# A change to a kernel

A Trainium2 kernel in Tile. Each change is traced through the code before it is run; then its result is given, and at the end why.

## The inputs

From the reference program:

~~~python
kernel_name = 'mk_gnn_ffn_d1_gnn_r8_c108a9'
~~~

The reference program's inputs, by name, type and shape:

~~~text
x: float32 [6250, 256]
src: int32 [206250]
dst: int32 [206250]
L0_gnn_W_heads: float32 [8, 64, 256]
L0_gnn_b_heads: float32 [8, 64]
L0_gnn_a_heads: float32 [8, 128]
L0_gnn_g_heads: float32 [8, 64]
L0_gnn_beta_heads: float32 [8, 64]
L0_gnn_W_out: float32 [256, 512]
L0_gnn_b_out: float32 [256]
L0_gnn_a_out: float32 [512]
L0_gnn_g_out: float32 [256]
L0_gnn_beta_out: float32 [256]
L0_ffn_router_w: float32 [8, 256]
L0_ffn_w1: float32 [8, 256, 256]
L0_ffn_b1: float32 [8, 256]
L0_ffn_w2: float32 [8, 256, 256]
L0_ffn_b2: float32 [8, 256]
~~~

## The kernel

This version passes the check below. Parts that the changes do not touch are left out, as marked.

~~~python
from contextlib import ExitStack
import concourse.bass as bass
import concourse.tile as tile
from concourse import mybir
from concourse._compat import with_exitstack
from concourse.masks import make_identity
F32 = mybir.dt.float32
BF16 = mybir.dt.bfloat16
F16 = mybir.dt.float16
I32 = mybir.dt.int32
AF = mybir.ActivationFunctionType
OP = mybir.AluOpType
AX = mybir.AxisListType
P = 128
ALPHA = 0.2
EPS = 1e-5
TILES = 35
GT = 5
PITCH = 36
CHUNK = 15
RUN = 72
KC = 5
def bcast(ap, parts=P):
    return bass.AP(tensor=ap.tensor, offset=ap.offset, ap=[[0, parts], *[list(x) for x in ap.ap]])
@with_exitstack
def kernel_body(ctx: ExitStack, tc: tile.TileContext, x, src, dst, w_heads, b_heads, a_heads,
# ... lines 27 to 29 left out
    N, F = x.shape
    E = src.shape[0]
    H, D = b_heads.shape
    HD = H * D
    R1 = HD + H
    R2 = F + 1
    NE = w1.shape[0]
    KF = F // P
    KH = HD // P
    NB = -(-N // P)
    LAST = N - (NB - 1) * P
    EP = 125
    EC = E // EP
    assert EP * EC == E
    CAP = TILES * P
    PIT = PITCH * P
    SLOTS = NB * PIT + E + RUN
    W = CHUNK * KC
    SEGS = EC // W
    assert SEGS * W == EC and 2 * NB <= P and RUN <= (PITCH - TILES) * P
    CB = 7
    assert NB % CB == 0
    tiles = [TILES] * NB
    mean_tiles = (E - N) * LAST // N + LAST
    tiles[NB - 1] = min(TILES, -(-(mean_tiles + 256) // (P * GT)) * GT)
    RBL = 3
    NCH = -(-NB // RBL)
    ZROW = NB * P
    dram = ctx.enter_context(tc.tile_pool(name="dram", bufs=1, space=bass.MemoryType.DRAM))
    srt = dram.tile([2 * SLOTS, 1], F16, name="srt")
    srow = dram.tile([NB * PIT], BF16, name="srow")
    tab1 = dram.tile([NB * P + 1, R1], F32, name="tab1")
# ... lines 62 to 76 stand in the diff
    nc.gpsimd.iota(iota_e, pattern=[[1, NE]], base=0, channel_multiplier=0, allow_small_or_imprecise_dtypes=True)
    zero = const.tile([1, R1], F32, name="zero")
    nc.vector.memset(zero, 0.0)
    nc.sync.dma_start(tab1[ZROW:, :], zero)
    nc.sync.dma_start(tab2[ZROW:, :], zero[:, :R2])
    dst_idx = [const.tile([P, RBL * PITCH], I32, name=f"dst_idx{c}") for c in range(NCH)]
    sloc = [const.tile([P, RBL * PITCH], F32, name=f"sloc{c}") for c in range(NCH)]
    over_i = const.tile([1, 1], I32, name="over_i")
    s1 = const.tile([P, NB, H], F32, name="s1")
    s2 = const.tile([P, NB, 1], F32, name="s2")
    sel1 = const.tile([P, NB, 3, H], BF16, name="sel1")
    sel2 = const.tile([P, NB, 3, 1], BF16, name="sel2")
    def pieces(pool, to, of, k):
        left = pool.tile([P, NB, k], F32, name=f"left{k}")
        nc.vector.tensor_copy(to[:, :, 0, :], of)
        nc.vector.tensor_sub(left, of, to[:, :, 0, :])
        nc.vector.tensor_copy(to[:, :, 1, :], left)
# ... lines 94 to 99 stand in the diff
    nc.sync.dma_start(src_i, src.rearrange("(p c) -> p c", p=EP))
    dst_i = sp.tile([EP, EC], I32, name="dst_i")
    nc.scalar.dma_start(dst_i, dst.rearrange("(p c) -> p c", p=EP))
    none = sp.tile([P, NB * PITCH], F16, name="none")
    nc.gpsimd.memset(none, 0.0)
    for i in range(2):
        nc.sync.dma_start(srt[i * SLOTS:i * SLOTS + NB * PIT, :].rearrange("(p c) k -> p (c k)", p=P), none)
    block_no = sp.tile([EP, NB, W], F16, name="block_no")
    nc.gpsimd.iota(block_no, pattern=[[1, NB], [0, W]], base=0, channel_multiplier=0,
                   allow_small_or_imprecise_dtypes=True)
    place_no = sp.tile([EP, RUN, W], F16, name="place_no")
    nc.gpsimd.iota(place_no, pattern=[[1, RUN], [0, W]], base=0, channel_multiplier=0,
                   allow_small_or_imprecise_dtypes=True)
    before = sp.tile([P, P], F16, name="before")
    nc.vector.tensor_scalar(before, iota_n, iota_p, None, op0=OP.is_gt)
    eye = sp.tile([P, P], F16, name="eye")
    nc.vector.tensor_copy(eye, ident)
    ones = sp.tile([P, P], F32, name="ones")
    nc.vector.memset(ones, 1.0)
    tmp = sp.tile([EP, EC], I32, name="tmp")
    tmp2 = sp.tile([EP, EC], I32, name="tmp2")
    dig = sp.tile([EP, EC], F16, name="dig")
    nc.vector.tensor_single_scalar(tmp, src_i, 7, op=OP.logical_shift_right)
    nc.vector.tensor_copy(dig, tmp)
    kept = sp.tile([EP, 2, EC], F16, name="kept")
    nc.vector.tensor_scalar(tmp, src_i, P - 1, 3, op0=OP.bitwise_and, op1=OP.logical_shift_left)
    nc.vector.tensor_single_scalar(tmp2, dst_i, 10, op=OP.logical_shift_right)
    nc.vector.scalar_tensor_tensor(kept[:, 0, :], tmp, 8.0, tmp2, op0=OP.add, op1=OP.add)
# ... lines 128 to 133 left out
    for d in range(1, CHUNK):
        same = sw.tile([EP, SEGS, CHUNK - 1, KC], F16, name="same")
        nc.vector.tensor_tensor(same[:, :, d - 1:, :], digs[:, :, d:, :], digs[:, :, :CHUNK - d, :], op=OP.is_equal)
# ... lines 137 to 139 left out
    nc.vector.tensor_single_scalar(start, iota_p, float(NB), op=OP.is_ge)
    nc.vector.tensor_scalar_mul(start, start, float(SLOTS - NB * PIT))
    nc.vector.scalar_tensor_tensor(start, iota_p, float(PIT), start, op0=OP.mult, op1=OP.add)
# ... lines 143 to 145 left out
    def batches(n, of):
        return [(i, min(i + of, n)) for i in range(0, n, of)]
    for g in range(SEGS):
        cols = slice(g * W, (g + 1) * W)
        here = sw.tile([EP, NB, W], F16, name="here", bufs=1)
        for lo, hi in batches(NB, 25):
            nc.vector.tensor_tensor(here[:, lo:hi], dig[:, None, cols].to_broadcast([EP, hi - lo, W]),
                                    block_no[:, lo:hi], op=OP.is_equal)
        up_ps = bank("ps", "up_ps")
# ... lines 155 to 161 left out
        pos = bank("pt", "pos")
        for lo, hi in batches(NB, 10):
            mine = sw.tile([EP, 10, W], F16, name="mine", bufs=3)
            nc.vector.tensor_mul(
                mine[:, :hi - lo].rearrange("p b (j k) -> p b j k", j=CHUNK),
                here[:, lo:hi].rearrange("p b (j k) -> p b j k", j=CHUNK),
                up[:EP, lo:hi, None, :].to_broadcast([EP, hi - lo, CHUNK, KC]))
            for b in range(lo, hi):
                nc.tensor.matmul(pos[:EP, :W], eye[:EP, :EP], mine[:, b - lo, :], start=(b == 0), stop=(b == NB - 1))
        place = sw.tile([EP, W], F16, name="place")
        nc.vector.tensor_add(place, pos[:EP, :W], left[:, cols])
        slot = sw.tile([EP, RUN, W], F16, name="slot")
        for r0, r1 in batches(RUN, 36):
            nc.vector.tensor_tensor(slot[:, r0:r1], place[:, None, :].to_broadcast([EP, r1 - r0, W]),
                                    place_no[:, r0:r1], op=OP.is_equal)
        what = sw.tile([EP, B2, W], F16, name="what")
        for i in range(2):
            for lo, hi in batches(NB, 25):
                nc.vector.tensor_mul(what[:, i * NB + lo:i * NB + hi], here[:, lo:hi],
                                     kept[:, i, None, cols].to_broadcast([EP, hi - lo, W]))
        c0 = g * KC
        nc.vector.tensor_tensor_scan(end[:B2, 1 + c0:1 + c0 + KC], count[:B2, c0:c0 + KC], count[:B2, c0:c0 + KC],
                                     initial=end[:B2, c0:c0 + 1], op0=OP.add, op1=OP.max)
        to = sw.tile([P, KC], I32, name="to")
        nc.vector.tensor_copy(to[:B2], end[:B2, c0:c0 + KC])
        for k in range(KC):
            run_ps = bank("acc", "run_ps")
# ... lines 189 to 191 left out
            run = sw.tile([P, RUN], F16, name="run", bufs=4)
            nc.scalar.copy(run[:B2], run_ps[:B2, :RUN])
            nc.gpsimd.indirect_dma_start(
                out=srt, out_offset=bass.IndirectOffsetOnAxis(ap=to[:B2, k:k + 1], axis=0),
                in_=run[:B2], in_offset=None)
    most = sp.tile([P, 2], F32, name="most")
    nc.vector.tensor_reduce(most[:NB, :1], count[:NB], axis=AX.X, op=OP.max)
# ... lines 199 to 201 left out
    nc.vector.tensor_single_scalar(room, iota_p, float(NB - 1), op=OP.is_ge)
    nc.vector.tensor_scalar(room, room, float((tiles[NB - 1] - TILES) * P), float(CAP), op0=OP.mult, op1=OP.add)
    nc.vector.tensor_tensor(most[:NB, 1:], most[:NB, 1:], room[:NB], op=OP.is_gt)
    over_ps = bank("pt", "over_ps")
    nc.tensor.matmul(over_ps[:, :2], ones[:NB, :], most[:NB, :], start=True, stop=True)
    over = sp.tile([P, 1], F32, name="over")
    nc.vector.tensor_reduce(over, over_ps[:, :2], axis=AX.X, op=OP.max)
# ... lines 209 to 211 left out
    nc.vector.tensor_scalar(good, over, -1.0, 1.0, op0=OP.mult, op1=OP.add)
    with ExitStack() as hs:
        hp = hs.enter_context(tc.tile_pool(name="h_c", bufs=1))
        hw = hs.enter_context(tc.tile_pool(name="h_w", bufs=2))
        C1 = HD + 2 * H
        wt = hp.tile([P, KF, C1], F32, name="wt")
        nc.scalar.dma_start(wt[:, :, :HD], w_heads.rearrange("(k p) n -> p k n", p=P))
        bias = hp.tile([P, C1], F32, name="bias")
        nc.scalar.dma_start(bias[:, :HD], bcast(b_heads.rearrange("h d -> (h d)")))
        pr = hp.tile([P, H, D], F32, name="pr")
        for i, part in enumerate((a_heads[:, D:], a_heads[:, :D])):
            av = hp.tile([P, H, D], F32, name=f"a_{i}")
            nc.scalar.dma_start(av, bcast(part))
            to = slice(HD + i * H, HD + (i + 1) * H)
            for of in [wt[:, k, :] for k in range(KF)] + [bias]:
                nc.vector.tensor_mul(pr, of[:, :HD].rearrange("p (h d) -> p h d", h=H), av)
                nc.vector.tensor_reduce(of[:, to], pr, axis=AX.X, op=OP.add)
# ... lines 229 to 231 left out
        nc.vector.tensor_copy(rest, bias[:1, :])
# ... lines 233 to 239 left out
        for c0 in range(0, NB, CB):
            xc = hw.tile([P, CB, F], F32, name="xc")
            full = min(CB, N // P - c0)
            if full < CB:
                nc.gpsimd.memset(xc[:, full, :], 0.0)
                nc.sync.dma_start(xc[:LAST, full, :], x[(NB - 1) * P:, :])
            nc.sync.dma_start(xc[:, :full, :], x[c0 * P:(c0 + full) * P, :].rearrange("(b p) f -> p b f", p=P))
            st = hw.tile([P, CB, nc.vector.BN_STATS_DIM], F32, name="st")
            mv = hw.tile([P, CB, 2], F32, name="mv")
            for i in range(CB):
                nc.vector.bn_stats(st[:, i, :], xc[:, i, :])
# ... lines 251 to 256 left out
            nc.vector.scalar_tensor_tensor(shift, mv[:, :, 0], -1.0, rstd, op0=OP.mult, op1=OP.mult)
            for i in range(CB):
                b = c0 + i
                xn = hw.tile([P, F], F32, name="xn")
                nc.scalar.activation(xn, xc[:, i, :], AF.Identity, scale=rstd[:, i:i + 1], bias=shift[:, i:i + 1])
                pt = bank("pt", "pt")
                for k in range(KF):
                    nc.tensor.transpose(pt[:, k * P:(k + 1) * P], xn[:, k * P:(k + 1) * P], ident)
                xt = hw.tile([P, KF, P], F32, name="xt")
                nc.scalar.copy(xt.rearrange("p k n -> p (k n)"), pt[:, :F])
                ph = bank("acc", "ph")
                pk = bank("ps", "pk")
                nc.tensor.matmul(ph, ones3, b3[:, :HD], start=True, stop=False)
                for k in range(KF):
                    nc.tensor.matmul(ph, xt[:, k, :], wt[:, k, :HD], start=False, stop=(k == KF - 1))
                nc.tensor.matmul(pk[:, :2 * H], ones3, b3[:, HD:], start=True, stop=False)
                for k in range(KF):
                    nc.tensor.matmul(pk[:, :2 * H], xt[:, k, :], wt[:, k, HD:], start=False, stop=(k == KF - 1))
                row = hw.tile([P, R1], F32, name="row")
                nc.scalar.copy(row[:, :HD], ph)
                nc.scalar.copy(row[:, HD:], pk[:, :H])
                nc.scalar.copy(s1[:, b, :], pk[:, H:2 * H])
                nc.sync.dma_start(tab1[b * P:(b + 1) * P, :], row)
        nc.sync.dma_start(ssrc1.rearrange("(b p) h -> p b h", p=P), s1)
        pieces(hp, sel1, s1, H)
    for c in range(NCH):
        n = min(RBL, NB - c * RBL) * PITCH
        t0 = c * RBL * PIT
        got = sw.tile([P, 2, P], F16, name="got")
        for i in range(2):
            nc.sync.dma_start(got[:n, i, :], srt[i * SLOTS + t0:i * SLOTS + t0 + n * P, :].rearrange(
                "(t p) k -> t (p k)", p=P))
        num = sw.tile([P, P], I32, name="num")
        nc.vector.tensor_scalar_mul(num[:n], got[:n, 0, :], good[:n])
        own = sw.tile([P, P], I32, name="own")
        nc.vector.tensor_single_scalar(own[:n], num[:n], 3, op=OP.logical_shift_right)
        lf = sw.tile([P, P], F32, name="lf")
        nc.vector.tensor_scalar_add(lf[:n], own[:n], -1.0)
        lb = sw.tile([P, P], BF16, name="lb")
        nc.vector.tensor_copy(lb[:n], lf[:n])
        nc.sync.dma_start(srow[t0:t0 + n * P].rearrange("(t p) -> t p", p=P), lb[:n])
        nc.vector.tensor_single_scalar(num[:n], num[:n], 7, op=OP.bitwise_and)
        df = sw.tile([P, P], F32, name="df")
        nc.vector.scalar_tensor_tensor(df[:n], num[:n], 1024.0, got[:n, 1, :], op0=OP.mult, op1=OP.add)
        void = sw.tile([P, P], F32, name="void")
        nc.vector.tensor_single_scalar(void[:n], lf[:n], 0.0, op=OP.is_lt)
        nc.vector.scalar_tensor_tensor(df[:n], void[:n], float(2 * ZROW), df[:n], op0=OP.mult, op1=OP.add)
        nc.vector.tensor_scalar_min(df[:n], df[:n], float(ZROW))
        pe = bank("pt", "pe")
        nc.tensor.transpose(pe[:, :n], df[:n, :], ident[:n, :n])
        nc.tensor.transpose(pe[:, P:P + n], lf[:n, :], ident[:n, :n])
        nc.vector.tensor_copy(dst_idx[c][:, :n], pe[:, :n])
# ... lines 309 to 386 stand in the diff
        gd = es.enter_context(tc.tile_pool(name=f"any_d{layer}", bufs=1, space=bass.MemoryType.DRAM))
        gc = es.enter_context(tc.tile_pool(name=f"any_c{layer}", bufs=1))
        gw = es.enter_context(tc.tile_pool(name=f"any_w{layer}", bufs=1))
        sums = gd.tile([rows + P, width], F32, name=f"sums{layer}")
        zeros = gc.tile([P, width], F32, name="zeros")
        nc.vector.memset(zeros, 0.0)
        for b in range(NB + 1):
            nc.sync.dma_start(sums[b * P:(b + 1) * P, :], zeros)
        lower = gc.tile([P, P], F32, name="lower")
        nc.vector.tensor_scalar(lower, iota_n, iota_p, None, op0=OP.is_lt)
        with tc.For_i(0, EC, 1) as i:
            si = gw.tile([EP, 1], I32, name="si")
            nc.sync.dma_start(si, src.rearrange("(p c) -> p c", p=EP)[:, bass.ds(i, 1)])
            di = gw.tile([EP, 1], I32, name="di")
            nc.sync.dma_start(di, dst.rearrange("(p c) -> p c", p=EP)[:, bass.ds(i, 1)])
            gt = gw.tile([EP, row], F32, name="gt_any")
            nc.gpsimd.indirect_dma_start(out=gt, out_offset=None, in_=table,
                                         in_offset=bass.IndirectOffsetOnAxis(ap=di, axis=0))
            sg = gw.tile([EP, k], F32, name="sg")
            nc.gpsimd.indirect_dma_start(out=sg, out_offset=None, in_=ssrc,
                                         in_offset=bass.IndirectOffsetOnAxis(ap=si, axis=0))
            nc.vector.tensor_add(sg, sg, gt[:, width:])
            ee = gw.tile([EP, k], F32, name="ee_any")
            edge_weights(gw, ee, sg)
            hv = gt[:, :width].rearrange("p (h d) -> p h d", h=k)
            nc.vector.tensor_mul(hv, hv, ee[:, :, None].to_broadcast([EP, k, width // k]))
# ... lines 413 to 416 left out
            pt = bank("pt", "pt_any")
            nc.tensor.transpose(pt[:, :EP], wide, ident[:EP, :EP])
            same = gw.tile([EP, EP], F32, name="same")
            nc.vector.tensor_scalar(same, pt[:EP, :EP], sf, None, op0=OP.is_equal)
# ... lines 421 to 423 left out
            nc.vector.tensor_reduce(many, prev, axis=AX.X, op=OP.max)
            to = gw.tile([EP, 1], F32, name="to")
            nc.vector.tensor_scalar(to, iota_p[:EP], float(rows), sf, op0=OP.add, op1=OP.subtract)
            nc.vector.scalar_tensor_tensor(to, to, many, sf, op0=OP.mult, op1=OP.add)
            ti = gw.tile([EP, 1], I32, name="ti")
            nc.vector.tensor_copy(ti, to)
            acc = bank("acc", "acc_any")
            nc.tensor.matmul(acc[:EP, :width], same, gt[:, :width], start=True, stop=True)
            old = gw.tile([EP, width], F32, name="old")
            nc.gpsimd.indirect_dma_start(out=old, out_offset=None, in_=sums,
                                         in_offset=bass.IndirectOffsetOnAxis(ap=ti, axis=0))
            nc.vector.tensor_add(old, old, acc[:EP, :width])
            nc.gpsimd.indirect_dma_start(out=sums, out_offset=bass.IndirectOffsetOnAxis(ap=ti, axis=0),
                                         in_=old, in_offset=None)
        return sums
    def middle(ms):
        mc = ms.enter_context(tc.tile_pool(name="mid_c", bufs=1))
        mw = ms.enter_context(tc.tile_pool(name="mid_w", bufs=2))
        C2 = F + 2
        gam = mc.tile([P, KH], F32, name="gam")
        bet = mc.tile([P, KH], F32, name="bet")
        with nc.allow_non_contiguous_dma(reason="a column of 128 features"):
            nc.scalar.dma_start(gam, g_heads.rearrange("h d -> (h d)").rearrange("(k p) -> p k", p=P))
            nc.scalar.dma_start(bet, beta_heads.rearrange("h d -> (h d)").rearrange("(k p) -> p k", p=P))
        wo = mc.tile([P, KH, C2], F32, name="wo")
        nc.scalar.dma_start(wo[:, :, :F], w_out.rearrange("(k p) n -> p k n", p=P))
        bo = mc.tile([P, C2], F32, name="bo")
        nc.scalar.dma_start(bo[:, :F], bcast(b_out))
        ao = mc.tile([P, 2, F], F32, name="ao")
        nc.scalar.dma_start(ao, bcast(a_out.rearrange("(s f) -> s f", s=2)))
        pr = mc.tile([P, F], F32, name="pr_m")
        for i in range(2):
            for of in [wo[:, k, :] for k in range(KH)] + [bo]:
                nc.vector.scalar_tensor_tensor(pr, of[:, :F], 1.0, ao[:, 1 - i, :], op0=OP.mult, op1=OP.mult,
# ... lines 458 to 464 stand in the diff
        def block_done(b, acc):
            av = acc.rearrange("p (h d) -> p h d", h=H)
            mean = mw.tile([P, H], F32, name="mean")
            nc.vector.tensor_reduce(mean, av, axis=AX.X, op=OP.add)
            nc.vector.tensor_scalar_mul(mean, mean, 1.0 / D)
            hc = mw.tile([P, H, D], F32, name="hc")
# ... lines 471 to 486 stand in the diff
                nc.scalar.activation(ht[:, k, :], pt[:, k * P:(k + 1) * P], AF.Relu, scale=gam[:, k:k + 1],
# ... lines 488 to 497 stand in the diff
            nc.vector.tensor_copy(s2[:, b, :], row[:, R2:])
        return block_done
    def tail(ts):
        BB = 4
        tp = ts.enter_context(tc.tile_pool(name="tok_c", bufs=1))
        tw = ts.enter_context(tc.tile_pool(name="tok_w", bufs=2))
        gam2 = tp.tile([P, F], F32, name="gam2")
        nc.scalar.dma_start(gam2, bcast(g_out))
        bet2 = tp.tile([P, F], F32, name="bet2")
        nc.scalar.dma_start(bet2, bcast(beta_out))
        rws = tp.tile([P, KF, NE], F32, name="rws")
        nc.scalar.dma_start(rws, router.rearrange("(k p) e -> p k e", p=P))
        w1s = tp.tile([P, NE, KF, F], F32, name="w1s")
        nc.scalar.dma_start(w1s, w1.rearrange("e (k p) n -> p e k n", p=P))
        b1s = tp.tile([P, NE, KF], F32, name="b1s")
        nc.scalar.dma_start(b1s, b1)
        b2s = tp.tile([NE, F], F32, name="b2s")
        nc.scalar.dma_start(b2s, b2)
        w2s = tp.tile([P, NE, KF, F], F32, name="w2s")
# ... lines 517 to 523 stand in the diff
                nc.vector.memset(xq[:, full, :], 0.0)
                nc.sync.dma_start(xq[:LAST, full, :], x[(NB - 1) * P:, :])
# ... lines 526 to 532 stand in the diff
            nc.vector.bn_aggr(m2, s6)
# ... lines 534 to 579 stand in the diff
                return tw.tile([P, BB, *dims], F32, name=name)[:, :nb]
            iota_b = iota_e[:, None, :].to_broadcast([P, nb, NE])
            red = scratch("red")
            nc.vector.tensor_reduce(red, logits, axis=AX.X, op=OP.max)
# ... lines 584 to 589 stand in the diff
            tops = []
            for i in range(2):
                top = scratch(f"top{i}")
                nc.vector.tensor_reduce(top, prob, axis=AX.X, op=OP.max)
                eq = scratch(f"eq{i}", NE)
                nc.vector.tensor_tensor(eq, prob, over_experts(top), op=OP.is_equal)
                nc.vector.scalar_tensor_tensor(eq, eq, -float(NE), iota_b, op0=OP.mult, op1=OP.add)
                lowest = scratch(f"lowest{i}")
                nc.vector.tensor_reduce(lowest, eq, axis=AX.X, op=OP.min)
                nc.vector.tensor_scalar_add(lowest, lowest, float(NE))
                one = scratch(f"one{i}", NE)
                nc.vector.tensor_tensor(one, iota_b, over_experts(lowest), op=OP.is_equal)
# ... lines 602 to 607 stand in the diff
            nc.vector.reciprocal(red, red)
# ... lines 609 to 674 stand in the diff
                nc.sync.dma_start(ssrc2.rearrange("(b p) h -> p b h", p=P), s2)
            sums = every_edge(es, 2, tab2, ssrc2, 1, F)
            done, more = tail(es)
            bw = es.enter_context(tc.tile_pool(name="back2", bufs=2))
# ... lines 679 to 685 stand in the diff
    import concourse.bacc as bacc
    from concourse.bass_utils import run_bass_kernel_spmd
    a = {k: np.asarray(v) for k, v in inputs.items()}
    H, D, F = a["L0_gnn_W_heads"].shape
    NE = a["L0_ffn_b1"].shape[0]
    laid = {
        "x": a["x"],
        "src": a["src"],
        "dst": a["dst"],
        "w_heads": a["L0_gnn_W_heads"].transpose(2, 0, 1).reshape(F, H * D),
        "b_heads": a["L0_gnn_b_heads"],
        "a_heads": a["L0_gnn_a_heads"],
        "g_heads": a["L0_gnn_g_heads"],
        "beta_heads": a["L0_gnn_beta_heads"],
        "w_out": a["L0_gnn_W_out"].T,
        "b_out": a["L0_gnn_b_out"],
        "a_out": a["L0_gnn_a_out"],
        "g_out": a["L0_gnn_g_out"],
        "beta_out": a["L0_gnn_beta_out"],
        "router": a["L0_ffn_router_w"].T,
        "w1": a["L0_ffn_w1"],
        "b1": a["L0_ffn_b1"].reshape(NE, F // P, P).transpose(2, 0, 1),
        "w2": a["L0_ffn_w2"],
        "b2": a["L0_ffn_b2"],
    }
    nc = bacc.Bacc("TRN2", target_bir_lowering=False, num_devices=1)
    arrays, args = {}, []
    for name, v in laid.items():
        v = np.ascontiguousarray(v)
        arrays[f"in_{name}_dram"] = v
        args.append(nc.dram_tensor(f"in_{name}_dram", v.shape, mybir.dt.from_np(v.dtype), kind="ExternalInput").ap())
    args.append(nc.dram_tensor("out_dram", a["x"].shape, F32, kind="ExternalOutput").ap())
# ... lines 718 to 721 left out
~~~

## The check

Each version is built for the chip and then run in the instruction-level simulator with its race detector on. The run must end, and the outputs must be finite and agree with the reference within bounds. A version can fail by a data race, a semaphore race, a deadlock, NaN or inf, wrong values, a read of memory that it has not written, or a refusal by the build. The simulator fills memory that was never written with NaN and refuses most reads of bytes that still belong to an earlier tile. Tile gives a tile its slot at its first write; tiles of one tag take their slots in the order in which the code first writes them, while other ready work may be reordered; a deadlock over slots is found when the kernel is built.

## Change 1, to the kernel above

~~~diff
--- before.py
+++ after.py
@@ -62,15 +62,17 @@
     ssrc1 = dram.tile([NB * P, H], F32, name="ssrc1")
     tab2 = dram.tile([NB * P + 1, R2], F32, name="tab2")
     const = ctx.enter_context(tc.tile_pool(name="const", bufs=1))
-    psum = ctx.enter_context(tc.tile_pool(name="psum", bufs=2, space=bass.MemoryType.PSUM))
+    banks = {}
+    def psum_of(stage, es, **bufs):
+        assert sum(bufs.values()) <= 8
+        banks["pool"] = es.enter_context(tc.tile_pool(name=f"psum_{stage}", bufs=1, space=bass.MemoryType.PSUM))
+        banks["bufs"] = bufs
     def bank(tag, name):
-        return psum.tile([P, 512], F32, tag=tag, name=name, bufs=1 if tag in ("ph", "iota") else 2)
+        return banks["pool"].tile([P, 512], F32, tag=tag, name=name, bufs=banks["bufs"][tag])
     ident = const.tile([P, P], F32, name="ident")
     make_identity(nc, ident)
     iota_n = const.tile([P, P], F32, name="iota_n")
     nc.gpsimd.iota(iota_n, pattern=[[1, P]], base=0, channel_multiplier=0, allow_small_or_imprecise_dtypes=True)
-    iota_ps = psum.tile([P, 512], F32, tag="iota", name="iota_ps", bufs=1)
-    nc.vector.tensor_copy(iota_ps[:, :P], iota_n)
     iota_p = const.tile([P, 1], F32, name="iota_p")
     nc.gpsimd.iota(iota_p, pattern=[[0, 1]], base=0, channel_multiplier=1, allow_small_or_imprecise_dtypes=True)
     iota_e = const.tile([P, NE], F32, name="iota_e")
@@ -94,6 +96,7 @@
         nc.vector.tensor_sub(left, left, to[:, :, 1, :])
         nc.vector.tensor_copy(to[:, :, 2, :], left)
     sort = ExitStack()
+    psum_of("sort", sort, acc=2, ps=2, pt=2, ph=1)
     sp = sort.enter_context(tc.tile_pool(name="sort", bufs=1))
     sw = sort.enter_context(tc.tile_pool(name="sort_w", bufs=2))
     src_i = sp.tile([EP, EC], I32, name="src_i")
@@ -309,78 +312,98 @@
         nc.vector.tensor_copy(sloc[c][:, :n], pe[:, P:P + n])
     sort.close()
     def edge_weights(pool, ee, sc):
-        lr = pool.tile(list(sc.shape), F32, name="lr")
+        lr = pool.tile(list(sc.shape), F32, name="lr", bufs=2)
         nc.vector.scalar_tensor_tensor(lr, sc, ALPHA, sc, op0=OP.mult, op1=OP.max)
         nc.scalar.activation(ee, lr, AF.Exp, scale=-1.0)
     def edges(es, layer, table, sel, k, width, block_done, more=None):
         row = width + k
-        eb = es.enter_context(tc.tile_pool(name=f"edge_b{layer}", bufs=6))
-        ew = es.enter_context(tc.tile_pool(name=f"edge_w{layer}", bufs=2))
-        state = {}
-        def first(b, g):
-            rb = eb.tile([P, GT * P], BF16, name="rb")
+        GB = 6 if k > 1 else 8
+        RB = 6
+        eb = es.enter_context(tc.tile_pool(name=f"edge_b{layer}", bufs=1))
+        if k > 1:
+            iota_ps = bank("iota", "iota_ps")
+            nc.vector.tensor_copy(iota_ps[:, :P], iota_n)
+        groups = [(b, g) for b in range(NB) for g in range(tiles[b] // GT)]
+        now = [{} for _ in groups]
+        accs = {}
+        def tile_of(n, name, shape, bufs, dtype=F32):
+            now[n][name] = eb.tile(shape, dtype, name=name, bufs=bufs)
+            return now[n][name]
+        def where(n):
+            b, g = groups[n]
+            return b, b // RBL, (b % RBL) * PITCH + g * GT
+        def sources(n):
+            b, g = groups[n]
             r0 = b * PIT + g * GT * P
-            nc.sync.dma_start(rb, bcast(srow[r0:r0 + GT * P]))
-            c, t0 = b // RBL, (b % RBL) * PITCH + g * GT
-            gt = ew.tile([P, GT, row], F32, name="gt", bufs=4)
+            nc.sync.dma_start(tile_of(n, "rb", [P, GT * P], RB, BF16), bcast(srow[r0:r0 + GT * P]))
+        def gather(n):
+            b, c, t0 = where(n)
+            gt = tile_of(n, "gt", [P, GT, row], GB)
             for j in range(GT):
                 nc.gpsimd.indirect_dma_start(
                     out=gt[:, j, :], out_offset=None, in_=table,
                     in_offset=bass.IndirectOffsetOnAxis(ap=dst_idx[c][:, t0 + j:t0 + j + 1], axis=0))
-            ot = ew.tile([P, GT * P], BF16, name="ot")
-            nc.vector.tensor_scalar(ot, rb, iota_p, None, op0=OP.is_equal)
-            ps = bank("ps", "ps")
+        def one_hot(n):
+            nc.vector.tensor_scalar(tile_of(n, "ot", [P, GT * P], 3, BF16), now[n]["rb"], iota_p, None, op0=OP.is_equal)
+        def source_sums(n):
+            ot = now[n]["ot"]
+            ps = now[n]["ps"] = bank("ps", "ps")
             for j in range(GT):
                 nc.tensor.matmul(ps[:, j * 3 * k:(j + 1) * 3 * k], ot[:, j * P:(j + 1) * P],
-                                 sel[:, b].rearrange("p t k -> p (t k)"), start=True, stop=True)
-            ssum = ps[:, 128:128 + GT * k].rearrange("p (j k) -> p j k", j=GT)
-            nc.vector.tensor_reduce(ssum, ps[:, :GT * 3 * k].rearrange("p (j t k) -> p j k t", j=GT, t=3), axis=AX.X,
-                                    op=OP.add)
-            sc = ew.tile([P, GT, k], F32, name="sc")
-            nc.vector.tensor_add(sc, ssum, gt[:, :, width:])
+                                 sel[:, groups[n][0]].rearrange("p t k -> p (t k)"), start=True, stop=True)
+        def weigh(n):
+            ssum = eb.tile([P, GT, k], F32, name="ssum", bufs=2)
+            nc.vector.tensor_reduce(ssum, now[n]["ps"][:, :GT * 3 * k].rearrange("p (j t k) -> p j k t", j=GT, t=3),
+                                    axis=AX.X, op=OP.add)
+            nc.vector.tensor_add(ssum, ssum, now[n]["gt"][:, :, width:])
             if k > 1:
-                ee = ps[:, 256:256 + GT * k].rearrange("p (j k) -> p j k", j=GT)
+                ee = now[n]["ee"] = bank("ee", "ee")[:, :GT * k].rearrange("p (j k) -> p j k", j=GT)
             else:
-                ee = ew.tile([P, GT, k], F32, name="ee")
-            edge_weights(ew, ee, sc)
-            hot = ew.tile([P, GT, P], F32, name="hot")
+                ee = tile_of(n, "ee", [P, GT, k], 3)
+            edge_weights(eb, ee, ssum)
+        def messages(n):
+            b, c, t0 = where(n)
+            gt, ee = now[n]["gt"], now[n]["ee"]
+            hot = tile_of(n, "hot", [P, GT, P], 3)
             sl = sloc[c][:, t0:t0 + GT]
             if k > 1:
                 nc.vector.tensor_tensor(hot, iota_ps[:, None, :P].to_broadcast([P, GT, P]),
                                         sl[:, :, None].to_broadcast([P, GT, P]), op=OP.is_equal)
-            else:
-                for j in range(GT):
-                    nc.vector.tensor_scalar(hot[:, j, :], iota_n, sl[:, j:j + 1], ee[:, j, :],
-                                            op0=OP.is_equal, op1=OP.mult)
-            return gt, ee, hot
-        def second(b, g, got):
-            gt, ee, hot = got
-            if g == 0:
-                state["acc"] = bank("acc", "acc")
-            acc = state["acc"]
-            if k > 1:
-                msg = ew.tile([P, GT, width], F32, name="msg")
+                msg = tile_of(n, "msg", [P, GT, width], 3)
                 nc.vector.tensor_mul(msg.rearrange("p j (h d) -> p j h d", h=k),
                                      gt[:, :, :width].rearrange("p j (h d) -> p j h d", h=k),
                                      ee[:, :, :, None].to_broadcast([P, GT, k, width // k]))
             else:
-                msg = gt
+                now[n]["msg"] = gt
+                for j in range(GT):
+                    nc.vector.tensor_scalar(hot[:, j, :], iota_n, sl[:, j:j + 1], ee[:, j, :],
+                                            op0=OP.is_equal, op1=OP.mult)
+        def add(n):
+            b, g = groups[n]
             last = tiles[b] // GT - 1
+            if g == 0:
+                accs[b] = bank("acc", "acc")
             for j in range(GT):
-                nc.tensor.matmul(acc[:, :width], hot[:, j, :], msg[:, j, :width], start=(g == 0 and j == 0),
-                                 stop=(g == last and j == GT - 1))
-            if g == last:
-                block_done(b, acc[:, :width])
-        pending = None
-        for b in range(NB):
-            for g in range(tiles[b] // GT):
-                got = first(b, g)
-                if pending is not None:
-                    second(*pending)
-                    if more:
-                        more()
-                pending = (b, g, got)
-        second(*pending)
+                nc.tensor.matmul(accs[b][:, :width], now[n]["hot"][:, j, :], now[n]["msg"][:, j, :width],
+                                 start=(g == 0 and j == 0), stop=(g == last and j == GT - 1))
+            now[n] = None
+            return b if g == last else None
+        stages = [(weigh, 2), (messages, 1), (source_sums, 4), (add, 0), (one_hot, 5), (sources, 5 + RB), (gather, GB)]
+        running = []
+        t = -5 - RB
+        with tc.manual_schedule():
+            while t < len(groups) or running or (more and more(len(groups))):
+                for stage, ahead in stages:
+                    if 0 <= t + ahead < len(groups):
+                        b = stage(t + ahead)
+                        if b is not None:
+                            running.append((t + 2, block_done(b, accs.pop(b)[:, :width])))
+                for of in list(running):
+                    if of[0] <= t and next(of[1], True):
+                        running.remove(of)
+                if more and t < len(groups):
+                    more()
+                t += 1
     def every_edge(es, layer, table, ssrc, k, width):
         row = width + k
         rows = NB * P
@@ -458,7 +481,7 @@
                                                accum_out=of[:, F + i:F + i + 1])
         ones_m = mc.tile([P, P], F32, name="ones_m")
         nc.vector.memset(ones_m, 1.0)
-        pw = bank("pt", "pw")
+        pw = bank("acc", "pw")
         for k in range(KH):
             nc.tensor.matmul(pw[:, :C2], ones_m, wo[:, k, :], start=(k == 0), stop=(k == KH - 1))
         nc.vector.tensor_sub(bo, bo, pw[:, :C2])
@@ -471,16 +494,20 @@
             nc.vector.tensor_sub(hc, av, mean[:, :, None].to_broadcast([P, H, D]))
             sq = mw.tile([P, H, D], F32, name="sq")
             nc.scalar.activation(sq, hc, AF.Square)
+            yield
             rs = mw.tile([P, H], F32, name="rs")
             nc.vector.tensor_reduce(rs, sq, axis=AX.X, op=OP.add)
             nc.vector.tensor_scalar(rs, rs, 1.0 / D, EPS, op0=OP.mult, op1=OP.add)
             nc.scalar.activation(rs, rs, AF.Sqrt)
+            yield
             nc.vector.reciprocal(rs, rs)
             nc.vector.tensor_mul(hc, hc, rs[:, :, None].to_broadcast([P, H, D]))
             hf = hc.rearrange("p h d -> p (h d)")
-            pt = bank("pt", "pt2")
+            pt = bank("mid", "pt2")
             for k in range(KH):
                 nc.tensor.transpose(pt[:, k * P:(k + 1) * P], hf[:, k * P:(k + 1) * P], ident)
+            yield
+            yield
             ht = mw.tile([P, KH, P], F32, name="ht")
             ex = mw.tile([P, KH, P], F32, name="ex")
             for k in range(KH):
@@ -488,10 +515,13 @@
                                      bias=bet[:, k:k + 1])
                 nc.scalar.activation(ex[:, k, :], pt[:, k * P:(k + 1) * P], AF.Exp, scale=gam[:, k:k + 1],
                                      bias=bet[:, k:k + 1])
+            yield
             nc.vector.scalar_tensor_tensor(ht, ex, 1.0, ht, op0=OP.min, op1=OP.add)
-            ph = bank("ph", "ph2")
+            ph = bank("mid", "ph2")
             for k in range(KH):
                 nc.tensor.matmul(ph[:, :C2], ht[:, k, :], wo[:, k, :], start=(k == 0), stop=(k == KH - 1))
+            yield
+            yield
             row = mw.tile([P, C2], F32, name="row2")
             nc.vector.tensor_add(row, ph[:, :C2], bo)
             nc.sync.dma_start(tab2[b * P:(b + 1) * P, :], row[:, :R2])
@@ -517,7 +547,7 @@
         for e in range(NE):
             nc.scalar.dma_start(w2s[:, e], w2[e].rearrange("(k p) n -> p k n", p=P))
         def load_x(c0):
-            xq = tw.tile([P, BB, F], F32, name="xq", bufs=3)
+            xq = tw.tile([P, BB, F], F32, name="xq", bufs=4)
             nb = min(BB, NB - c0)
             full = min(nb, N // P - c0)
             if full < nb:
@@ -526,7 +556,7 @@
             if full:
                 nc.sync.dma_start(xq[:, :full, :], x[c0 * P:(c0 + full) * P, :].rearrange("(b p) f -> p b f", p=P))
             return xq
-        def normed(to, of):
+        def scale_of(of):
             s6 = tw.tile([P, nc.vector.BN_STATS_DIM], F32, name="s6")
             m2 = tw.tile([P, 2], F32, name="m2")
             nc.vector.bn_stats(s6, of)
@@ -534,46 +564,62 @@
             r = tw.tile([P, 1], F32, name="r")
             nc.vector.tensor_scalar_add(r, m2[:, 1:], EPS)
             nc.scalar.activation(r, r, AF.Sqrt)
+            return m2, r
+        def normed(to, of, m2, r):
             nc.vector.reciprocal(r, r)
             nc.vector.tensor_scalar(to, of, m2[:, 0:1], r, op0=OP.subtract, op1=OP.mult)
-        state = {"next": load_x(0)}
+        state = {"next": load_x(0), "credit": 0.0}
         todo = []
         def block_done(b, acc):
             i = b % BB
             c0 = b - i
             nb = min(BB, NB - c0)
             if i == 0:
+                while len(todo) > 1:
+                    more(1)
                 state["x"] = state["next"]
                 if c0 + BB < NB:
                     state["next"] = load_x(c0 + BB)
-                state["tokt"] = tw.tile([P, KF, BB * P], F32, name="tokt")
-                state["logits"] = tw.tile([P, BB, NE], F32, name="logits")
+                state["tokt"] = tw.tile([P, KF, BB * P], F32, name="tokt", bufs=3)
+                state["logits"] = tw.tile([P, BB, NE], F32, name="logits", bufs=3)
             xq, tokt, logits = state["x"], state["tokt"], state["logits"]
+            xc = xq[:, i, :]
+            m2, r = scale_of(acc)
+            yield
             hb = tw.tile([P, F], F32, name="hb")
-            normed(hb, acc)
+            normed(hb, acc, m2, r)
             nc.vector.tensor_mul(hb, hb, gam2)
             nc.vector.tensor_add(hb, hb, bet2)
             ex = tw.tile([P, F], F32, name="ex2")
             nc.scalar.activation(ex, hb, AF.Exp)
+            yield
             nc.vector.tensor_scalar(ex, ex, 1.0, -1.0, op0=OP.min, op1=OP.add)
             nc.vector.scalar_tensor_tensor(ex, hb, 0.0, ex, op0=OP.max, op1=OP.add)
-            xc = xq[:, i, :]
             nc.vector.tensor_add(xc, xc, ex)
+            m2, r = scale_of(xc)
+            yield
             tok = tw.tile([P, F], F32, name="tok")
-            normed(tok, xc)
+            normed(tok, xc, m2, r)
             nc.vector.tensor_add(xc, xc, tok)
             pt = bank("pt", "pt3")
             for k in range(KF):
                 nc.tensor.transpose(pt[:, k * P:(k + 1) * P], tok[:, k * P:(k + 1) * P], ident)
+            yield
+            yield
             nc.scalar.copy(tokt[:, :, i * P:(i + 1) * P], pt[:, :F].rearrange("p (k n) -> p k n", k=KF))
+            yield
             pl = bank("pt", "pl")
             for k in range(KF):
                 nc.tensor.matmul(pl[:, :NE], tokt[:, k, i * P:(i + 1) * P], rws[:, k, :],
                                  start=(k == 0), stop=(k == KF - 1))
+            yield
+            yield
             nc.vector.tensor_copy(logits[:, i, :], pl[:, :NE])
             if i == nb - 1:
-                todo.append(experts(c0, nb, xq, tokt, routes(logits[:, :nb, :], nb)))
-        def routes(logits, nb):
+                comb = tw.tile([P, BB, NE], F32, name="comb", bufs=3)
+                yield from routes(logits[:, :nb, :], nb, comb[:, :nb])
+                todo.append(experts(c0, nb, xq, tokt, comb))
+        def routes(logits, nb, comb):
             def over_experts(v):
                 return v[:, :, None].to_broadcast([P, nb, NE])
             def scratch(name, *dims):
@@ -584,6 +630,7 @@
             nc.vector.tensor_sub(logits, logits, over_experts(red))
             prob = scratch("prob", NE)
             nc.scalar.activation(prob, logits, AF.Exp)
+            yield
             nc.vector.tensor_reduce(red, prob, axis=AX.X, op=OP.add)
             nc.vector.reciprocal(red, red)
             nc.vector.tensor_mul(prob, prob, over_experts(red))
@@ -602,6 +649,7 @@
                 if i == 0:
                     nc.vector.scalar_tensor_tensor(prob, one, -2.0, prob, op0=OP.mult, op1=OP.add)
                 tops.append((top, one))
+                yield
             (t0, o0), (t1, o1) = tops
             nc.vector.tensor_add(red, t0, t1)
             nc.vector.tensor_scalar_max(red, red, 1e-12)
@@ -609,66 +657,105 @@
             for t, o in tops:
                 nc.vector.tensor_mul(t, t, red)
                 nc.vector.tensor_mul(o, o, over_experts(t))
-            comb = tw.tile([P, BB, NE], F32, name="comb")
-            nc.vector.tensor_add(comb[:, :nb], o0, o1)
-            return comb
+            nc.vector.tensor_add(comb, o0, o1)
         def experts(c0, nb, xq, tokt, comb):
             W = nb * P
-            for i in range(nb):
-                pc = bank("ph", "pc")
-                nc.tensor.transpose(pc[:NE, :P], comb[:, i, :], ident)
-                ct = tw.tile([NE, P], F32, name="ct")
-                nc.vector.tensor_copy(ct, pc[:NE, :P])
-                pb2 = bank("iota", "pb2")
-                nc.tensor.matmul(pb2[:, :F], ct, b2s, start=True, stop=True)
-                nc.vector.tensor_add(xq[:, i, :], xq[:, i, :], pb2[:, :F])
-            yield True
-            for e in range(NE):
-                h1 = tw.tile([P, KF, BB * P], F32, name="h1")
-                for f in range(KF):
-                    ph = bank("pt", "ph3")
+            pairs = [(i, min(i + 2, nb)) for i in range(0, nb, 2)]
+            ct = tw.tile([NE, BB * P], F32, name="ct")
+            def combine():
+                pc = bank("ffn", "pc")
+                for i in range(nb):
+                    nc.tensor.transpose(pc[:NE, i * P:(i + 1) * P], comb[:, i, :], ident)
+                return lambda: nc.vector.tensor_copy(ct[:, :W], pc[:NE, :W])
+            def biases(lo, hi):
+                pb2 = bank("ffn", "pb2")
+                for i in range(lo, hi):
+                    nc.tensor.matmul(pb2[:, (i - lo) * F:(i - lo + 1) * F], ct[:, i * P:(i + 1) * P], b2s,
+                                     start=True, stop=True)
+                return lambda: nc.vector.tensor_add(
+                    xq[:, lo:hi, :], xq[:, lo:hi, :], pb2[:, :(hi - lo) * F].rearrange("p (i f) -> p i f", f=F))
+            def inner(e, f, h1):
+                ph = bank("ffn", "ph3")
+                for k in range(KF):
+                    nc.tensor.matmul(ph[:, :W], w1s[:, e, k, f * P:(f + 1) * P], tokt[:, k, :W],
+                                     start=(k == 0), stop=(k == KF - 1))
+                return lambda: nc.scalar.activation(h1[:, f, :W], ph[:, :W], AF.Gelu, bias=b1s[:, e, f:f + 1])
+            def outer(e, lo, hi, h1):
+                py = bank("ffn", "py")
+                for i in range(lo, hi):
                     for k in range(KF):
-                        nc.tensor.matmul(ph[:, :W], w1s[:, e, k, f * P:(f + 1) * P], tokt[:, k, :W],
-                                         start=(k == 0), stop=(k == KF - 1))
-                    nc.scalar.activation(h1[:, f, :W], ph[:, :W], AF.Gelu, bias=b1s[:, e, f:f + 1])
+                        nc.tensor.matmul(py[:, (i - lo) * F:(i - lo + 1) * F], h1[:, k, i * P:(i + 1) * P],
+                                         w2s[:, e, k, :], start=(k == 0), stop=(k == KF - 1))
+                def take():
+                    for i in range(lo, hi):
+                        nc.vector.scalar_tensor_tensor(xq[:, i, :], py[:, (i - lo) * F:(i - lo + 1) * F],
+                                                       comb[:, i, e:e + 1], xq[:, i, :], op0=OP.mult, op1=OP.add)
+                return take
+            def all_steps():
+                yield combine()
+                h1s = {}
+                for e in range(NE + 1):
+                    if e < NE:
+                        h1s[e] = tw.tile([P, KF, BB * P], F32, name="h1")
+                        for f in range(KF):
+                            yield inner(e, f, h1s[e])
+                    for lo, hi in pairs:
+                        if e == 0:
+                            yield biases(lo, hi)
+                        else:
+                            yield outer(e - 1, lo, hi, h1s[e - 1])
+            behind = []
+            todo_steps = all_steps()
+            while True:
+                if len(behind) > 1:
+                    behind.pop(0)()
+                take = next(todo_steps, None)
+                if take is None:
+                    break
+                behind.append(take)
                 yield True
-                for i in range(nb):
-                    py = bank(("ph", "iota")[i % 2], "py")
-                    for k in range(KF):
-                        nc.tensor.matmul(py[:, :F], h1[:, k, i * P:(i + 1) * P], w2s[:, e, k, :],
-                                         start=(k == 0), stop=(k == KF - 1))
-                    nc.vector.scalar_tensor_tensor(xq[:, i, :], py[:, :F], comb[:, i, e:e + 1], xq[:, i, :],
-                                                   op0=OP.mult, op1=OP.add)
+            for take in behind:
+                take()
                 yield True
             if c0 + nb == NB:
                 nc.sync.dma_start(out[(NB - 1) * P:, :], xq[:LAST, nb - 1, :])
                 nb -= 1
             if nb:
                 nc.sync.dma_start(out[c0 * P:(c0 + nb) * P, :].rearrange("(b p) f -> p b f", p=P), xq[:, :nb, :])
-        def more(steps=1):
+        def more(steps=None):
+            if steps is None:
+                state["credit"] = min(state["credit"] + 1.5, 2.0)
+                steps = int(state["credit"])
+                state["credit"] -= steps
+            some = bool(todo)
             while todo and steps:
                 if next(todo[0], None):
                     steps -= 1
                 else:
                     todo.pop(0)
+            return some
         return block_done, more
     with ExitStack() as es:
+        psum_of("first", es, acc=2, ps=2, ee=2, mid=1, iota=1)
         edges(es, 1, tab1, sel1, H, HD, middle(es))
         pieces(es.enter_context(tc.tile_pool(name="sel2", bufs=1)), sel2, s2, 1)
     with ExitStack() as es:
+        psum_of("second", es, acc=2, ps=2, ffn=3, pt=1)
         done, more = tail(es)
         edges(es, 2, tab2, sel2, 1, F, done, more)
-        more(NE * 64)
     with tc.If(nc.values_load(over_i[:1, :1], min_val=0, max_val=1) > 0):
         with ExitStack() as es:
+            psum_of("first_any", es, acc=2, pt=2, mid=1)
             sums = every_edge(es, 1, tab1, ssrc1, H, HD)
             done = middle(es)
             bw = es.enter_context(tc.tile_pool(name="back", bufs=2))
             for b in range(NB):
                 got = bw.tile([P, HD], F32, name="got")
                 nc.sync.dma_start(got, sums[b * P:(b + 1) * P, :])
-                done(b, got)
+                for _ in done(b, got):
+                    pass
         with ExitStack() as es:
+            psum_of("second_any", es, acc=1, pt=2, ffn=3)
             gd = es.enter_context(tc.tile_pool(name="any_s", bufs=1, space=bass.MemoryType.DRAM))
             ssrc2 = gd.tile([NB * P, 1], F32, name="ssrc2")
             with nc.allow_non_contiguous_dma(reason="one element of a node"):
@@ -679,7 +766,8 @@
             for b in range(NB):
                 got = bw.tile([P, F], F32, name="got2")
                 nc.sync.dma_start(got, sums[b * P:(b + 1) * P, :])
-                done(b, got)
+                for _ in done(b, got):
+                    pass
                 more(NE * 64)
 def kernel(**inputs):
     import numpy as np
~~~

### Trace

1. The hunks, in order.
- Setup: the single PSUM pool becomes one pool per stage, made by `psum_of`. `bank` looks up pool and count in `banks`, and `iota_ps` leaves the setup.
- `sort`: takes its own pool with acc 2, ps 2, pt 2, ph 1.
- `edge_weights`: `lr` gets two buffers.
- `edges`: becomes seven stages run at offsets inside `tc.manual_schedule()`. Tags are `rb`, `gt`, `ot`, `hot`, `msg`, `ee`, `ssum`, and banks `ps`, `ee`, `acc`, `iota`.
- `middle`: becomes a generator. `pw` moves to `acc`, `pt2` and `ph2` to `mid`.
- `tail`: becomes a generator. `xq` has 4 buffers, `tokt`, `logits` and `comb` 3. `experts` emits steps through `ffn` banks, each evacuation running later.
- `more`: gains a credit and a return value.
- Callers: new pools, and the fallback drains the generators.

2. Sizes. `EP * EC == E` and `SEGS * W == EC` make E a multiple of 125*75 = 9375. `NB % CB == 0` and `2 * NB <= P` allow NB = 49, 56 or 63, among smaller values. N = 6250 with E = 33N = 206250 fits: NB = 49, LAST = 106, SEGS = 22. This is an inference. Full blocks have 35 tiles, so 7 groups. The last has 200000*106//6250+106 = 3498, plus 256, giving 30 tiles, so 6 groups. `ph` fills 512 columns, so HD = 512. `py` holds two F-wide slices, so F = 256 fits and KF = 2.

3. PSUM tags against pools. First: 2+2+2+1+1 = 8 banks; `edges` uses ps, ee, acc, iota, and `middle` uses acc and mid. Second: 2+2+3+1 = 8; k is 1 there, so `ee` is SBUF and `iota_ps` is not touched. First_any: acc, pt, mid. Second_any: acc, pt, ffn. Every printed tag is in its dictionary. The sort lines 155 to 161 and 189 to 191 are left out; whether they use another tag is not visible.

4. Do the stage offsets exhaust a tag, given that program order is kept? Iteration t runs weigh(t+2), messages(t+1), source_sums(t+4), add(t), one_hot(t+5), sources(t+11), gather(t+GB).
- `rb`: one_hot(t+5) reads before sources(t+11) writes. Live are t+6..t+11, six, for 6 slots.
- `gt`, second layer: add(t) reads gt t as `msg`, then gather(t+8) writes. Live are t+1..t+8, eight for 8.
- `gt`, first layer: its last reader is messages(t+1), and gather(t+6) follows, so t+2..t+6 are live, plus room.
- `ps`: weigh(t+2) reads before source_sums(t+4) writes; t+3 and t+4 are live, two for 2.
- `ee`: weigh(t+2) writes while t+1 awaits messages; two for 2.
- `ot`, `hot`, `msg`: at most two live of three.
The exact fits hold only because of the order in `stages`, which puts each reader ahead of the writer.

5. First trips. t = -11 runs sources(0). In layer 2 gather(0) runs at -8, one_hot(0) at -5, source_sums(0) at -4, weigh(0) at -2, messages(0) at -1, add(0) at 0. Every `now[n][...]` entry exists before it is read. At the end the guard `t + ahead < len(groups)` stops late stages, and the loop goes on while `running` is nonempty.

6. Accumulators. Block b ends at t, b+1 starts at t+1, b+2 at t+8. `block_done` starts at t+2. `middle` reads acc only before its first yield. `tail` reads it at t+2 and again in `normed(hb, acc, m2, r)` at t+3. Both are emitted before t+8, so two banks suffice. Each accumulation keeps a bank to itself, so no other `start` clears its bits.

7. Does `mid=1` close a cycle? Counting yields in `middle`: pt2 at step 3 (t+4), read at step 5 (t+6); ph2 at step 6 (t+7), read at step 8 (t+9). The next block starts at t+9, with pt2 at t+11. With the short last block it starts at t+8 and writes pt2 at t+10, still after t+9. Even five groups would work: both fall in t+9, and `running` serves the older one first. Four groups would invert the order, but the count inferred is six.

8. `pt=1` in the second layer: pt3 at step 4 (t+5), read at step 6 (t+7); pl at step 7 (t+8), read at step 9 (t+10). The next pt3 comes at t+12, or t+11 for the short block. The order is sound.

9. Can `xq` run out? At batch m's first step, `while len(todo) > 1: more(1)` leaves at most one queued batch. Batch m-1 is not yet queued: its last block finishes routes at step 12, about t+13, while batch m begins at t+9. So the queue holds m-2 at most. Live are m-2, m-1, m and the prefetched m+1, which is four for 4. `tokt` needs at most m-2, m-1, m, three for 3. `comb` has the same bound. Generators take `state["x"]` at their first step, in block order, so the right tile is captured.

10. Expert steps with the delayed takes. Before step s is emitted, step s-2's take has run, so at most two of the three `ffn` banks are held. For nb = 4: combine 0, inner(0,·) 1-2, biases 3-4, inner(1,·) 5-6, outer(0,·) 7-8, inner(2,·) 9-10. `ct` is written before step 2 and read at 3. h1[0] is complete before step 4 and read at 7. h1[2] reuses its slot in the take before step 11, after 7 and 8. For nb = 1 (block 48): combine 0, inner 1-2, biases 3, inner 4-5, outer(0) 6, inner 7-8, outer(1) 9. The closing pair is tightest: inner(NE-1,1) is s, outer(NE-2) s+1, outer(NE-1) s+2, and s's take runs before s+2.

11. Several groups share one `py` or `pb2` bank. A PSUM rule of the Trainium skill says a first matmul clears written-bits over the whole bank but leaves the data. Each `i` finishes its k loop before the next `i` starts, so no open sum is lost. The transposes into `pc` accumulate nothing.

12. Operands. `weigh` reduces PSUM into SBUF `ssum`. The hot mask reads one PSUM input (`iota_ps`) and SBUF `sl`; `msg` reads SBUF `gt` and PSUM `ee`. The vector engine's limit of one PSUM tensor input is kept. ACT writes fp32 to `ee`. GpSimd touches no PSUM. Unwritten data: `ct[:, :W]`, `comb[:, i]` and `tokt[:, k, :W]` are written for exactly nb blocks.

13. Termination and space. A `yield` gives None, so a generator leaves `running` only on exhaustion through `next(of[1], True)`. Then `more(len(groups))` drains `todo` and returns False when it is empty. The last routes append before `running` empties, so the last batch is not lost. `tab2` and `s2` are complete before layer 2. The largest layer 1 tiles are `gt` at about 62 KB and `msg` at 31 KB per partition; the remaining printed ones are much smaller, well below 208 KiB together.

14. Fallback. Its loops over the blocks are unrolled outside the manual schedule; `for _ in done(b, got)` completes each block, and `more(NE * 64)` clears the queue. Single-bank `mid` sees pt2, ph2 in strict sequence.

15. Weighing. No fault appears. The riskiest new access is the reuse of exactly filled slots, chiefly `gt` in layer 2 and single-bank `mid` and `pt`. The `stages` order closes the first, and 7 and 6 groups per block close the others. What remains is the unprinted sort lines and the inferred sizes. The forecast is that the version passes.

Verdict before the run: it passes the check (chance of passing: 80 in 100).

### Result

The version passed the check. It also gave the right result on a Trainium2 chip.

## Why change 1 passed

A near version deadlocked:

~~~text
DeadlockException: Deadlock detected!
Tile xq_26233 (needed by I-26234, InstDMACopy from kernel.py::557) is waiting for a slot of tag 'xq' (without tag= or offset=, a tile's tag is its name) of pool 'tok_w' (bufs=3); all of that tag's slots are held by xq_22622, xq_23231, xq_24614.
Tile gt_26685 (needed by I-26688, InstDMACopy from kernel.py::343) is waiting for a slot of tag 'gt' (without tag= or offset=, a tile's tag is its name) of pool 'edge_b2' (bufs=8); all of that tag's slots are held by gt_26217, gt_26275, gt_26333, gt_26401, gt_26462, gt_26524, gt_26574, gt_26629.
If the tiles on a line above must be live at the same time, raise bufs= for their tag or give some of them another tag.
[cut]
~~~

From that version to this one:

~~~diff
--- before.py
+++ after.py
@@ -548,5 +548,5 @@
             nc.scalar.dma_start(w2s[:, e], w2[e].rearrange("(k p) n -> p k n", p=P))
         def load_x(c0):
-            xq = tw.tile([P, BB, F], F32, name="xq", bufs=3)
+            xq = tw.tile([P, BB, F], F32, name="xq", bufs=4)
             nb = min(BB, NB - c0)
             full = min(nb, N // P - c0)
@@ -576,11 +576,11 @@
             nb = min(BB, NB - c0)
             if i == 0:
+                while len(todo) > 1:
+                    more(1)
                 state["x"] = state["next"]
                 if c0 + BB < NB:
                     state["next"] = load_x(c0 + BB)
-                while len(todo) > 1:
-                    more(1)
-                state["tokt"] = tw.tile([P, KF, BB * P], F32, name="tokt")
-                state["logits"] = tw.tile([P, BB, NE], F32, name="logits")
+                state["tokt"] = tw.tile([P, KF, BB * P], F32, name="tokt", bufs=3)
+                state["logits"] = tw.tile([P, BB, NE], F32, name="logits", bufs=3)
             xq, tokt, logits = state["x"], state["tokt"], state["logits"]
             xc = xq[:, i, :]
@@ -617,5 +617,5 @@
             nc.vector.tensor_copy(logits[:, i, :], pl[:, :NE])
             if i == nb - 1:
-                comb = tw.tile([P, BB, NE], F32, name="comb")
+                comb = tw.tile([P, BB, NE], F32, name="comb", bufs=3)
                 yield from routes(logits[:, :nb, :], nb, comb[:, :nb])
                 todo.append(experts(c0, nb, xq, tokt, comb))
@@ -706,7 +706,11 @@
                             yield outer(e - 1, lo, hi, h1s[e - 1])
             behind = []
-            for take in all_steps():
+            todo_steps = all_steps()
+            while True:
                 if len(behind) > 1:
                     behind.pop(0)()
+                take = next(todo_steps, None)
+                if take is None:
+                    break
                 behind.append(take)
                 yield True
~~~

The tightest place is the prefetch in `block_done`: `state["next"] = load_x(c0 + BB)` writes the `xq` of batch m+1 at the start of batch m. Batch m is then in use, and batch m-1 is not yet in `todo`: its last block reaches `todo.append` at t+13, batch m starts at t+9. Batch m-2 may still sit in `todo`, and its experts still read and store its `xq`. That makes four live tiles.

`bufs=4` keeps this right: it holds the four; the drain, `while len(todo) > 1:` with `more(1)`, now stands before `load_x`. In the near version `xq` had three slots and the drain stood after `load_x`.

Its message names the slots, though not the place of the drain: `xq_26233` waits while `xq_22622`, `xq_23231` and `xq_24614` hold all three slots. Likely these are m-2, m-1 and m; the message does not name the batches. Under `tc.manual_schedule()` the instructions that would free the oldest tile are issued after the load that waits for its slot. The stuck `gt_26685` is likely a consequence, since `gt` and its stages are the same in both versions. The rule that decides, one slot per live tile of a tag, comes from the message and the code. Whether four slots alone or the move alone would do was not run.

The trace in hindsight. The forecast was right. Step 9 decided it: it counted m-2, m-1, m and the prefetched m+1, "four for 4", and named the drain line; the near version's message shows that three slots were too few with the drain after `load_x`. Recounting the stage offsets, bank totals, yield positions, expert steps and group counts gives the same numbers. One sentence is false: step 4 says that the exact fits hold only because `stages` puts each reader ahead of the writer, but for `ee` the writer `weigh` stands ahead of the reader `messages`, and two slots hold t+1 and t+2 all the same. The slot counts of step 4 stand. Step 3 left open the unprinted sort lines; the pass settles that their bank tags build. The sizes in step 2 were inferred, and steps 7 and 8 used the six groups of the last block from them. Step 15 ranked `gt` and the single-bank tags as riskiest, whereas the `xq` count closed in step 9 is where the near version broke.

To carry over. When a prefetch is combined with deferred work that still uses older tiles of the same tag under a fixed issue order, count the live tiles at the prefetch itself, and check that the code which drains old work is issued before it.
